# A change to a kernel

A Trainium2 kernel in Tile. Each change is traced through the code before it is run; then its result is given, and at the end why.

## The inputs

From the reference program:

~~~python
kernel_name = 'mk_gps_d2_gnn_r32_2c89e6'
~~~

The reference program's inputs, by name, type and shape:

~~~text
x: float32 [3125, 256]
src: int32 [53125]
dst: int32 [53125]
edge_type_64: int32 [53125]
edge_weight: float32 [53125]
L0_gnn_W: float32 [256, 256]
L0_gnn_b: float32 [256]
L0_mix_W_qkv: float32 [256, 768]
L0_mix_b_qkv: float32 [768]
L0_mix_W_out: float32 [256, 256]
L0_mix_b_out: float32 [256]
L0_ffn_router_w: float32 [32, 256]
L0_ffn_router_b: float32 [32]
L0_ffn_W1: float32 [32, 256, 64]
L0_ffn_b1: float32 [32, 64]
L0_ffn_W2: float32 [32, 64, 256]
L0_ffn_b2: float32 [32, 256]
L1_gnn_query_emb: float32 [256]
L1_gnn_Wq: float32 [256, 256]
L1_gnn_bq: float32 [256]
L1_gnn_Wk: float32 [256, 256]
L1_gnn_bk: float32 [256]
L1_gnn_Wv: float32 [256, 256]
L1_gnn_bv: float32 [256]
L1_gnn_rel_w: float32 [64, 64]
L1_gnn_Wo: float32 [256, 256]
L1_gnn_bo: float32 [256]
L1_gnn_gamma: float32 [256]
L1_gnn_beta: float32 [256]
L1_mix_W_qkv: float32 [256, 384]
L1_mix_W_out: float32 [128, 256]
L1_mix_b_out: float32 [256]
L1_ffn_W_gat: float32 [256, 16]
L1_ffn_att_src: float32 [4, 4]
L1_ffn_att_dst: float32 [4, 4]
L1_ffn_b_gat: float32 [16]
L1_ffn_ln_gamma: float32 [16]
L1_ffn_ln_beta: float32 [16]
L1_ffn_W1: float32 [4, 256, 512]
L1_ffn_b1: float32 [4, 512]
L1_ffn_W2: float32 [4, 512, 256]
L1_ffn_b2: float32 [4, 256]
L1_ffn_edge_index: int32 [2, 32768]
~~~

## The kernel

This version passes the check below. Parts that the changes do not touch are left out, as marked.

~~~python
import math
from contextlib import ExitStack
import numpy as np
import concourse.bacc as bacc
import concourse.bass as bass
import concourse.tile as tile
from concourse import mybir
from concourse.bass_utils import run_bass_kernel_spmd
from concourse.masks import make_identity
F32 = mybir.dt.float32
BF16 = mybir.dt.bfloat16
I32 = mybir.dt.int32
AF = mybir.ActivationFunctionType
OP = mybir.AluOpType
AX = mybir.AxisListType
PSUM = bass.MemoryType.PSUM
DRAM = bass.MemoryType.DRAM
P = 128
N = 3125
D = 256
KB = D // P
NT = 25
NP = NT * P
# ... lines 24 to 26 left out
C = 416
# ... lines 28 to 39 left out
SLOTS = [38, 25, 23, 22, 21, 20, 20, 19, 19, 18, 18, 17, 17, 17, 16, 16, 15, 15, 15, 14, 13, 13, 12, 11, 10]
# ... lines 41 to 47 left out
class Net:
    def __init__(self, ctx, tc, ins, out):
        self.tc, self.nc, self.a, self.out = tc, tc.nc, ins, out
        nc = self.nc
        self.const = const = ctx.enter_context(tc.tile_pool(name="const", bufs=1))
        self.dram = ctx.enter_context(tc.tile_pool(name="dram", bufs=1, space=DRAM))
        self.xs = const.tile([P, NT, D], F32, name="xs")
# ... lines 55 to 61 left out
        self.ident = const.tile([P, P], F32, name="ident")
# ... lines 63 to 71 left out
        self.before = const.tile([P, P], F32, name="before")
        nc.vector.tensor_scalar(self.before, self.iota, self.iotap, None, op0=OP.is_lt)
        self.ones = const.tile([P, P], F32, name="ones")
        nc.vector.memset(self.ones, 1.0)
        self.eps = const.tile([P, 2], F32, name="eps")
# ... lines 77 to 89 left out
    def layernorm(self, work, src, dst, rstd=None):
        nc = self.nc
        st = work.tile([P, 6], F32, name="ln_st")
        mv = work.tile([P, 2], F32, name="ln_mv")
        sd = work.tile([P, 2], F32, name="ln_sd")
# ... lines 95 to 99 left out
    def transpose_to(self, ps, src, dst):
        nc = self.nc
        pT = ps.tile([P, KB, P], F32, name="pT")
        for k in range(KB):
            nc.tensor.transpose(pT[:, k, :], src[:, k * P:(k + 1) * P], self.ident)
        nc.scalar.copy(dst, pT)
    def mm_rows(self, out, xT, w, bias=None):
# ... lines 107 to 145 left out
    def layer0(self):
# ... lines 147 to 150 left out
        with ExitStack() as ctx:
            big = ctx.enter_context(tc.tile_pool(name="l0_big", bufs=1))
            work = ctx.enter_context(tc.tile_pool(name="l0_work", bufs=3))
            xT = big.tile([P, KB, NP], F32, name="xT")
# ... lines 155 to 167 left out
            with tc.tile_pool(name="l0_ps1", bufs=2, space=PSUM) as ps:
                for t in range(NT):
                    xn = work.tile([P, D], F32, name="xn")
# ... lines 171 to 173 left out
                    py = ps.tile([P, D], F32, name="py")
# ... lines 175 to 180 left out
                    pw = ps.tile([P, D], F32, name="py")
# ... lines 182 to 185 left out
                pw = ps.tile([P, D], F32, name="py")
                self.mm_rows(pw[0:1], b_v.unsqueeze(2), w_o, b_o)
                nc.scalar.copy(b_vo, pw[0:1])
            with tc.tile_pool(name="l0_ps2", bufs=1, space=PSUM) as ps, \
# ... lines 190 to 192 left out
                for t in range(NT):
# ... lines 194 to 202 left out
                    st = work.tile([P, 2, 6], F32, name="mx_st")
                    mv = work.tile([P, 2, 2], F32, name="mx_mv")
# ... lines 205 to 208 left out
                    sd = work.tile([P, 3, 2], F32, name="mx_sd")
# ... lines 210 to 230 left out
                kv = big.tile([P, KB, D], F32, name="kv")
# ... lines 232 to 288 left out
                        at = ep.tile([P, D], F32, name="at", bufs=6)
                        nc.sync.dma_start(at, agg[k][t * P:(t + 1) * P, :])
                        nc.vector.tensor_add(self.xs[:, t, :], self.xs[:, t, :], at)
    def experts(self):
# ... lines 293 to 295 left out
        with ExitStack() as ctx:
            big = ctx.enter_context(tc.tile_pool(name="ex_big", bufs=1, reuse_waits="tile"))
            work = ctx.enter_context(tc.tile_pool(name="ex_work", bufs=3, reuse_waits="tile"))
# ... lines 299 to 306 left out
            xT = big.tile([P, KB, NP], F32, name="xT")
            lg = big.tile([P, NT, NE], F32, name="lg")
            oh = big.tile([P, NT, NE], F32, name="oh")
            ohT = big.tile([NE, NP], F32, name="ohT")
# ... lines 311 to 317 left out
            with tc.tile_pool(name="ex_ps1", bufs=2, space=PSUM, reuse_waits="tile") as ps:
                for t in range(NT):
                    xn = work.tile([P, D], F32, name="xn")
# ... lines 321 to 333 left out
                for a0 in range(0, NT, 4):
                    w = min(4, NT - a0)
                    pt = ps.tile([NE, 4, P], F32, name="pt")
# ... lines 337 to 341 left out
            with tc.tile_pool(name="ex_ps2", bufs=3, space=PSUM, reuse_waits="tile") as ps, \
                    tc.tile_pool(name="ex_h", bufs=1, reuse_waits="tile") as hp:
# ... lines 344 to 377 left out
    def segment_max(self, pool, ps, vals, first, dr, dstf, hi, lo, top):
        nc = self.nc
        for g in range(0, CB, 4):
# ... lines 381 to 398 left out
            pt = ps.tile([P, 4, NT, 5], F32, name="sm_pt")
# ... lines 400 to 415 left out
    def look_up(self, pool, ps, table, width, hi, ohr, out, g, n=4):
# ... lines 417 to 424 left out
    def layer1(self):
# ... lines 426 to 430 left out
        with ExitStack() as octx:
            keep = octx.enter_context(tc.tile_pool(name="l1_keep", bufs=1))
# ... lines 433 to 435 left out
            gam = self.load_row(keep, "gam", a["rel_gamma"], P)
# ... lines 437 to 455 left out
                xT = big.tile([P, KB, NP], F32, name="xT")
# ... lines 457 to 520 left out
            sc = keep.tile([P, C, 4], F32, name="sc")
            top = keep.tile([P, NT, 4], F32, name="top")
            nc.vector.memset(top, -BIG)
            with tc.tile_pool(name="l1_edge", bufs=2) as ep, \
                    tc.tile_pool(name="l1_ps3", bufs=2, space=PSUM) as ps:
# ... lines 526 to 594 left out
            with tc.tile_pool(name="l1_out", bufs=3) as work, \
                    tc.tile_pool(name="l1_ps5", bufs=2, space=PSUM) as ps:
                for t in range(NT):
# ... lines 598 to 612 left out
                    uT = work.tile([P, KB, P], F32, name="uT")
# ... lines 614 to 622 left out
    def routed(self):
# ... lines 624 to 627 left out
        with ExitStack() as octx:
            keep = octx.enter_context(tc.tile_pool(name="rt_keep", bufs=1))
            xT = keep.tile([P, KB, NP], F32, name="xT")
# ... lines 631 to 639 left out
            with ExitStack() as ctx:
# ... lines 641 to 657 left out
                with tc.tile_pool(name="rt_ps1", bufs=2, space=PSUM) as ps:
                    for t in range(NT):
                        xn = work.tile([P, D], F32, name="xn")
# ... lines 661 to 806 left out
class Fast(Net):
# ... lines 808 to 821 left out
    def mm_rows(self, out, xT, w, bias=None):
# ... lines 823 to 829 left out
    def prepare(self, ctx):
        tc, nc, a = self.tc, self.nc, self.a
        keep = ctx.enter_context(tc.tile_pool(name="pr_keep", bufs=1, reuse_waits="tile"))
# ... lines 833 to 844 left out
        self.later = keep.tile([3, 2], F32, name="later")
# ... lines 846 to 848 left out
        with ExitStack() as ctx:
            one = ctx.enter_context(tc.tile_pool(name="pr_one", bufs=1, reuse_waits="tile"))
            work = ctx.enter_context(tc.tile_pool(name="pr_work", bufs=4, reuse_waits="tile"))
            ps = ctx.enter_context(tc.tile_pool(name="pr_ps", bufs=1, space=PSUM, reuse_waits="tile"))
# ... lines 853 to 881 left out
            parts = one.tile([P, 5, NT + 1], BF16, name="parts")
# ... lines 883 to 916 left out
            slots = one.tile([P, NT], F32, name="slots")
# ... lines 918 to 935 left out
            for t in range(NT):
                xn = work.tile([P, D], F32, name="xn")
# ... lines 938 to 940 left out
    def ordered(self, one, ps, deg, parts, places=None):
# ... lines 942 to 953 left out
        NQ = 3
# ... lines 955 to 960 left out
        last = one.tile([P, NQ], F32, name="last")
        for q in range(NQ):
            ql = slice(q * Q * NT, (q + 1) * Q * NT)
            pt = ps.tile([P, 512], F32, name="g2a")
            pb = ps.tile([P, 512], F32, name="g2b")
            nc.tensor.matmul(pt[:, :Q * NT], onesb, oh[:, q * Q:(q + 1) * Q, :], start=True, stop=True)
            nc.tensor.matmul(pb[:, :Q * NT], since, oh[:, q * Q:(q + 1) * Q, :], start=True, stop=True)
            nc.vector.tensor_tensor_scan(flat[:, ql], pt[:, :Q * NT], nothing, carry, op0=OP.add, op1=OP.add)
            nc.vector.tensor_copy(last[:, q:q + 1], flat[:, (q + 1) * Q * NT - 1:(q + 1) * Q * NT])
            carry = last[:, q:q + 1]
# ... lines 971 to 975 left out
        rankf = places if places is not None else one.tile([P, 2, NT], F32, name="rankf")
# ... lines 977 to 986 left out
        for g in range(0, NT, G):
# ... lines 988 to 990 left out
            nc.vector.tensor_mul(
                what, hi[:, gs].unsqueeze(2).to_broadcast([P, G, NJ, NT]),
                parts[:, :, gs].rearrange("p j t -> p t j").unsqueeze(3).to_broadcast([P, G, NJ, NT]))
            for t in range(g, g + G):
                nc.tensor.matmul(placed, lo[:, t - g, :], what[:, t - g], start=(t == 0), stop=(t == NT - 1))
        at = one.tile([P, NJ, NT], F32, name="at")
        nc.vector.tensor_copy(at, placed)
        return at
    def sources(self, ctx):
        tc, nc, a = self.tc, self.nc, self.a
        B = 8
# ... lines 1002 to 1008 left out
        one = ctx.enter_context(tc.tile_pool(name="g2_one", bufs=1, reuse_waits="tile"))
        work = ctx.enter_context(tc.tile_pool(name="g2_work", bufs=2, reuse_waits="tile"))
        ps = ctx.enter_context(tc.tile_pool(name="g2_ps", bufs=1, space=PSUM, reuse_waits="tile"))
        dst = one.tile([P, C2], I32, name="dst2")
        slot = one.tile([P, C2], F32, name="slot2")
# ... lines 1014 to 1020 left out
        add = one.tile([P, NT, B + 1], F32, name="add2")
        nc.vector.memset(add, 0.0)
        on = one.tile([P, NT * (B + 1)], F32, name="on2")
        nc.vector.memset(on, 1.0)
        nc.vector.memset(on.rearrange("p (t c) -> p t c", t=NT)[:, :, 0:1], 0.0)
        yield
        for b in range(C2 // B):
# ... lines 1028 to 1030 left out
            part = work.tile([P, 2, B], I32, name="part2")
            nc.vector.tensor_scalar(part[:, 0], dst[:, bl], 7, None, op0=OP.logical_shift_right)
            nc.vector.tensor_scalar(part[:, 1], dst[:, bl], P - 1, None, op0=OP.bitwise_and)
            partf = work.tile([P, 3, B], F32, name="partf2")
            nc.vector.tensor_copy(partf[:, :2], part)
# ... lines 1036 to 1047 left out
            for i in range(0, B, 4):
                pt = ps.tile([P, 4, P], BF16, name="g2a")
                for j in range(4):
                    nc.tensor.transpose(pt[:, j, :], lo[:, i + j, :], self.identb)
                nc.scalar.copy(rw[:, i:i + 4], pt)
# ... lines 1053 to 1069 left out
            yield
# ... lines 1071 to 1074 left out
        nc.vector.tensor_scalar(over, slot, float(GS), None, op0=OP.is_ge)
        nc.vector.scalar_tensor_tensor(slot, dst, float(GS), slot, op0=OP.mult, op1=OP.add)
# ... lines 1077 to 1081 left out
    def source_order(self):
        tc, nc = self.tc, self.nc
        with tc.tile_pool(name="g2_end", bufs=1, reuse_waits="tile") as one,                 tc.tile_pool(name="g2_end_ps", bufs=1, space=PSUM, reuse_waits="tile") as ps:
            parts = one.tile([P, 5, NT], BF16, name="parts2")
            nc.vector.tensor_copy(parts[:, 0], self.iota[:, :NT])
            nc.vector.tensor_copy(parts[:, 1], self.iotap.to_broadcast([P, NT]))
            nc.vector.tensor_copy(parts[:, 2], self.deg2)
            nc.vector.tensor_copy(parts[:, 3:], self.place)
            at = self.ordered(one, ps, self.deg2, parts)
# ... lines 1091 to 1102 left out
    def source_lists(self):
# ... lines 1104 to 1106 left out
        after = mybir.DependencyInfo(mybir.DependencyClass.NoSync, mybir.DependencyReason.DATA)
        done = []
        for c in range(C2):
# ... lines 1110 to 1119 left out
            done.append(ins)
        self.last_scatters = done[-NCH:]
    def neighbours(self):
# ... lines 1123 to 1126 left out
        for t in range(NT):
            if SLOTS2[t]:
# ... lines 1129 to 1133 left out
                for to in self.last_scatters:
                    tc.add_manual_dep(ins.ins, to.name, wait, reason="the last scatters")
                self.nbrs.append(nb)
    def edges_of(self, t):
        nc = self.nc
        S = SLOTS[t]
# ... lines 1140 to 1151 left out
        S2 = S + S % 2
        typ = self.slotted.tile([P, S2], F32, name=f"typ{t}")
# ... lines 1154 to 1156 left out
        nc.vector.tensor_copy(typ, e3[:, 1, :S2])
# ... lines 1158 to 1162 left out
        self.voids.append(void)
        self.srcs.append(src)
        self.typs.append(typ)
        self.wts.append(wt)
    def relations(self, ctx):
        nc, a = self.nc, self.a
        HD, NR = 64, 64
        keep = ctx.enter_context(self.tc.tile_pool(name="rel_keep", bufs=1, side="right", reuse_waits="tile"))
# ... lines 1171 to 1182 left out
    def selectors(self, pool):
        nc = self.nc
        HD = 64
        S = max(SLOTS) + max(SLOTS) % 2
        self.sel = pool.tile([S, S, HD], BF16, name="sel")
        nc.vector.tensor_tensor(self.sel, self.iota[:S, :S].unsqueeze(2).to_broadcast([S, S, HD]),
                                self.iotap[:S].unsqueeze(2).to_broadcast([S, S, HD]), op=OP.is_equal)
        self.mod = pool.tile([P, 1], F32, name="mod")
        nc.vector.tensor_scalar(self.mod, self.iotap, float(HD), -float(HD), op0=OP.is_ge, op1=OP.mult)
        nc.vector.tensor_add(self.mod, self.mod, self.iotap)
# ... lines 1193 to 1199 stand in the diff
        return typT
# ... lines 1201 to 1207 stand in the diff
        ohT = pool.tile([P, 4, P], BF16, name="ohT", bufs=3)
        nc.vector.tensor_scalar(ohT[:, :n // 2], pt[:, :n // 2], self.mod, None, op0=OP.is_equal)
        return ohT
    def relation_rows(self, ps, t, ohT, g):
        nc = self.nc
        HD = 64
        n = min(8, SLOTS[t] + SLOTS[t] % 2 - g)
        pr = ps.tile([P, 8, HD], F32, name="pr", bufs=2)
        for i in range(n // 2):
            for k in range(3):
                nc.tensor.matmul(pr[:, 2 * i:2 * i + 2, :], ohT[:, i, :], self.relb[:, k],
                                 start=(k == 0), stop=(k == 2))
        return pr
    def slots(self, t, ep, eps, w_y):
        nc = self.nc
        S = SLOTS[t]
# ... lines 1224 to 1238 left out
        both = eps.tile([P, 2, D], F32, name="sums", bufs=2)
        for k in range(KB):
            nc.tensor.transpose(both[:, 0, k * P:(k + 1) * P], acc[:, k * P:(k + 1) * P], self.ident)
        nc.scalar.copy(aT, both[:, 0].rearrange("p (k n) -> p k n", k=KB))
        pg = both[:, 1]
        self.mm_rows(pg, aT, w_y)
        nc.vector.tensor_add(self.xs[:, t, :], self.xs[:, t, :], pg)
    def first_mixer(self, ctx, q2T, nq, kvo):
        tc, nc, a = self.tc, self.nc, self.a
        big = ctx.enter_context(tc.tile_pool(name="mx_big", bufs=1, reuse_waits="tile"))
        work = ctx.enter_context(tc.tile_pool(name="mx_work", bufs=3, reuse_waits="tile"))
        ps = ctx.enter_context(tc.tile_pool(name="mx_ps", bufs=1, space=PSUM, reuse_waits="tile"))
# ... lines 1251 to 1261 left out
        for c in range(KB):
            pw = ps.tile([P, D], F32, name="pqv")
            self.mm_rows(pw, w_vT[:, :, c * P:(c + 1) * P], w_o)
            nc.scalar.copy(w_vo[:, c, :], pw)
# ... lines 1266 to 1271 left out
        nc.scalar.copy(b_vo, pw[0:3])
# ... lines 1273 to 1276 left out
        for t in range(NT):
            r = rows(t)
            cols = slice(t * P, (t + 1) * P)
            xn = work.tile([P, D], F32, name="xn")
            self.layernorm(work, self.xs[:, t, :], xn)
            xT = work.tile([P, KB, P], F32, name="xT", bufs=2)
            self.transpose_to(ps, xn, xT)
# ... lines 1284 to 1289 left out
            nc.vector.tensor_add(self.xs[:, t, :], self.xs[:, t, :], pvo)
            st = work.tile([P, 2, 6], F32, name="mx_st")
            mv = work.tile([P, 2, 2], F32, name="mx_mv")
            nc.vector.bn_stats(st[:, 0, :], pq)
            nc.vector.bn_stats(st[:, 1, :], pkv[:, 0:D])
            for k in range(2):
                nc.vector.bn_aggr(mv[:, k, :], st[:, k, :])
            sd = work.tile([P, 3, 2], F32, name="mx_sd")
            nc.scalar.activation(sd[:, 0, :], mv[:, :, 1], AF.Sqrt, bias=self.eps[:, 1:2],
                                 scale=float(D))
            nc.vector.reciprocal(sd[:, 1, :], sd[:, 0, :])
            nc.vector.scalar_tensor_tensor(sd[:, 2, :], mv[:, :, 0], -1.0, sd[:, 1, :],
# ... lines 1302 to 1306 left out
            nc.scalar.activation(q2, pq, AF.Square, bias=sd[:, 2, 0:1], scale=sd[:, 1, 0:1])
            nc.scalar.activation(k2, pkv[:, 0:D], AF.Square, bias=sd[:, 2, 1:2],
                                 scale=sd[:, 1, 1:2])
            nc.scalar.copy(v, pkv[:, D:])
# ... lines 1311 to 1317 left out
        kv = big.tile([P, KB, D], F32, name="kv")
# ... lines 1319 to 1323 left out
        nc.scalar.activation(cn, csum, AF.Sqrt)
        nc.vector.tensor_scalar_max(cn, cn, 1e-12)
        nc.vector.reciprocal(cn, cn)
# ... lines 1327 to 1336 left out
        nc.scalar.activation(nq, nq, AF.Sqrt)
        nc.vector.tensor_scalar_max(nq, nq, 1e-12)
        nc.vector.reciprocal(nq, nq)
        nc.vector.tensor_scalar(nq, nq, 1.0 / math.sqrt(N), None, op0=OP.mult)
    def front(self, q2T, qT, kvtab, own):
# ... lines 1342 to 1344 left out
        with ExitStack() as ctx:
            big = ctx.enter_context(tc.tile_pool(name="l0_big", bufs=1, reuse_waits="tile"))
            ep = ctx.enter_context(tc.tile_pool(name="l0_edge", bufs=2, reuse_waits="tile"))
            eps = ctx.enter_context(tc.tile_pool(name="l0_eps", bufs=1, space=PSUM, reuse_waits="tile"))
# ... lines 1349 to 1352 left out
            for t in range(NT):
                nc.gpsimd.indirect_dma_start(
                    out=self.xs[:, t, :], out_offset=None, in_=a["x"],
                    in_offset=bass.IndirectOffsetOnAxis(ap=self.pidx[:, t:t + 1], axis=0))
            counted = self.sources(ctx)
            next(counted)
            with ExitStack() as mctx:
                self.first_mixer(mctx, q2T, nq, kvo)
            fb = ctx.enter_context(tc.tile_pool(name="ff_big", bufs=1, reuse_waits="tile"))
            fw = ctx.enter_context(tc.tile_pool(name="ff_work", bufs=2, reuse_waits="tile"))
            ps = ctx.enter_context(tc.tile_pool(name="ff_ps", bufs=1, space=PSUM, reuse_waits="tile"))
# ... lines 1364 to 1389 left out
            for w, n, n1, name in ((w_kv, 2 * D, 2 * D, "rel_bkv"), (w_qm, D, D + P, "rel_bq")):
# ... lines 1391 to 1399 left out
                biases.append(self.terms(fb, name, row))
            b_kv, b_qm = biases
            def chosen(ts, xT):
# ... lines 1403 to 1405 left out
                for j, t in enumerate(ts):
# ... lines 1407 to 1409 left out
                    nc.vector.scalar_tensor_tensor(self.xs[:, t, :], po, nq[:, t:t + 1],
                                                   self.xs[:, t, :], op0=OP.mult, op1=OP.add)
                    xn = fw.tile([P, D], F32, name="xn")
                    self.layernorm(fw, self.xs[:, t, :], xn)
                    self.transpose_to(ps, xn, xT[:, :, cols])
                    pl = ps.tile([P, NE], F32, name="pT")
# ... lines 1416 to 1424 left out
                ohT = fw.tile([NE, 512], F32, name="ohT", bufs=1)
                offT = fw.tile([NE, 512], BF16, name="offT", bufs=1)
                pt = ps.tile([NE, 4, P], F32, name="pT")
                for j in range(w):
                    nc.tensor.transpose(pt[:, j, :], oh[:, j, :], self.ident)
                nc.scalar.copy(ohT[:, :w * P].rearrange("e (j p) -> e j p", p=P), pt[:, :w, :])
                nc.vector.tensor_scalar(offT[:, :w * P], ohT[:, :w * P], -1.0, None, op0=OP.add)
                return ohT, offT
            def experts(ts, xT, ohT, offT):
                w = len(ts)
                n = w * P
                pos = [ps.tile([P, 2, D], F32, name="po", bufs=2) for _ in range((w + 1) // 2)]
                for j in range(w):
                    nc.tensor.matmul(pos[j // 2][:, j % 2], ohT[:, j * P:(j + 1) * P], b2,
                                     start=(j % 2 == 0), stop=False)
                for m in range(M):
# ... lines 1441 to 1446 left out
                    nc.scalar.activation(h[:, :n], ph[:, :n], AF.Relu, bias=b1[:, m:m + 1])
# ... lines 1448 to 1450 left out
                for j, t in enumerate(ts):
                    nc.vector.scalar_tensor_tensor(self.xs[:, t, :], pos[j // 2][:, j % 2], 0.0,
                                                   self.xs[:, t, :], op0=OP.max, op1=OP.add)
# ... lines 1454 to 1457 left out
            def projections(ts):
                n0, n = ts[0] * P, len(ts) * P
                xT = fw.tile([P, KB, 512], F32, name="xT")
                vm = fw.tile([P, 4, P], F32, name="vm", bufs=1)
                for j, t in enumerate(ts):
                    xq = fw.tile([P, 2 * D], F32, name="xq")
                    self.layernorm(fw, self.xs[:, t, :], xq[:, D:])
                    cols = slice(j * P, (j + 1) * P)
                    self.transpose_to(ps, xq[:, D:], xT[:, :, cols])
# ... lines 1467 to 1470 left out
                    kv = fw.tile([P, 2 * D], F32, name="kv")
                    nc.scalar.copy(kv[:, :D], pkv[:, :D])
                    nc.vector.tensor_copy(kv[:, D:], pkv[:, D:])
                    nc.scalar.activation(xq[:, :D], pqm[:, 0:D], AF.Copy, scale=64 ** -0.5)
                    nc.vector.tensor_copy(vm[:, j, :], pqm[:, D:])
                    self.stored.append(nc.gpsimd.indirect_dma_start(
                        out=kvtab[:, :], in_=kv, in_offset=None,
                        out_offset=bass.IndirectOffsetOnAxis(ap=self.pid[:, t:t + 1], axis=0)).ins)
                    nc.sync.dma_start(own[t * P:(t + 1) * P, :], xq)
# ... lines 1480 to 1482 left out
                nc.scalar.copy(qT[:, n0:n0 + n], pk[:, :n])
# ... lines 1484 to 1494 left out
                nc.scalar.activation(ek[:, :r], pk[:, :r], AF.Exp, bias=m[:, 0:1], accum_out=m[:, 1:2])
                pe = ps.tile([P, 4, P], F32, name="pT")
                ekT = fw.tile([P, 4, P], F32, name="h", bufs=3)
                for j in range(len(ts)):
                    nc.tensor.transpose(pe[:rows(ts[j]), j, :], ek[:, j * P:j * P + rows(ts[j])], self.ident)
                if ts[-1] == NT - 1:
                    nc.scalar.copy(ekT[:LAST, 0], pe[:LAST, 0])
                else:
                    nc.scalar.copy(ekT, pe)
                pc = ps.tile([P, P], F32, name="ph")
                for j, t in enumerate(ts):
# ... lines 1506 to 1515 left out
            for t0 in range(0, NT, 4):
                ts = range(t0, min(t0 + 4, NT))
                for t in ts:
                    self.slots(t, ep, eps, w_y)
                    for _ in range(2):
                        next(counted, None)
                xT = fw.tile([P, KB, 512], F32, name="xT")
                ohT, offT = chosen(ts, xT)
                experts(ts, xT, ohT, offT)
                projections(ts)
    def layers(self):
# ... lines 1527 to 1531 left out
        with ExitStack() as octx:
            self.slotted = octx.enter_context(tc.tile_pool(name="slotted", bufs=1, reuse_waits="tile"))
            mix = octx.enter_context(tc.tile_pool(name="l1_mix", bufs=1, side="right", reuse_waits="tile"))
# ... lines 1535 to 1543 left out
            with ExitStack() as mctx:
                one = mctx.enter_context(tc.tile_pool(name="l1_q2", bufs=1, side="right", reuse_waits="tile"))
# ... lines 1546 to 1549 left out
                with tc.tile_pool(name="l1_ctx", bufs=1, side="right", reuse_waits="tile") as cp, \
                        tc.tile_pool(name="l1_ps2", bufs=1, space=PSUM, reuse_waits="tile") as ps:
# ... lines 1552 to 1557 left out
                    nc.vector.reciprocal(den, self.den1)
                    pc = ps.tile([P, P], F32, name="pk")
                    nc.tensor.transpose(pc, ctx, self.ident)
                    ctxT = cp.tile([P, P], F32, name="ctxT")
                    nc.vector.tensor_copy(ctxT, pc)
                    pcw = ps.tile([P, D], F32, name="pk")
                    nc.tensor.matmul(pcw, ctxT, w_mo, start=True, stop=True)
                    nc.vector.tensor_scalar(cw, pcw, den, None, op0=OP.mult)
            keep = octx.enter_context(tc.tile_pool(name="l1_keep", bufs=1, reuse_waits="tile"))
            w_o = self.load_kb(keep, "w_o", a["rel_wo"])
# ... lines 1568 to 1587 stand in the diff
                            rr = self.relation_rows(ps, t, ohT, g)
                            if g + 8 < S:
                                ohT = self.relation_one_hots(ep, ps, t, typT, g + 8)
                        r0 = g % 8
                        kv = ep.tile([P, 4, 2 * D], F32, name="kv", bufs=14)
                        groups.append((g, n, kv))
                        for j in range(n):
                            nc.gpsimd.indirect_dma_start(
                                out=kv[:, j, :], out_offset=None, in_=kvtab[:, :],
                                in_offset=bass.IndirectOffsetOnAxis(ap=self.srcs[t][:, g + j:g + j + 1],
                                                                    axis=0))
                        k = kv[:, :n, :D]
                        k4 = k.rearrange("p j (h d) -> p j h d", d=HD)
                        nc.vector.tensor_tensor(
# ... lines 1602 to 1607 stand in the diff
                    m = ep.tile([P, 2, 4], F32, name="m")
                    nc.vector.tensor_reduce(m[:, 0, :], s4, axis=AX.X, op=OP.max)
# ... lines 1610 to 1622 stand in the diff
                            v = kv[:, j, D:]
                            if j == 3 and g % 8 == 0:
                                v4 = v.rearrange("p (h d) -> p h d", d=HD)
                                nc.vector.tensor_mul(v4, v4, sc[:, s, :].unsqueeze(2).to_broadcast([P, 4, HD]))
                            else:
                                for h in range(4):
# ... lines 1629 to 1649 stand in the diff
                    nc.scalar.dma_start(att[:, j, :], row_bcast(a[n], P))
                self.htab = self.dram.tile([NP + 1, 20], F32, name="htab")
                none = keep.tile([1, 20], F32, name="none")
# ... lines 1653 to 1680 stand in the diff
                    for i, t in enumerate(ts):
                        ins = nc.gpsimd.indirect_dma_start(
                            out=self.htab[:NP, :], in_=hx[:, i, :], in_offset=None,
                            out_offset=bass.IndirectOffsetOnAxis(ap=self.pid[:, t:t + 1], axis=0)).ins
# ... lines 1685 to 1725 stand in the diff
        with tc.If(bad < 1) as cmp:
            self.routed_by_slots()
        with cmp.Else():
            for t in range(NT):
                nc.gpsimd.indirect_dma_start(
                    out=self.xtab[:, :], in_=self.xs[:, t, :], in_offset=None,
                    out_offset=bass.IndirectOffsetOnAxis(ap=self.pid[:, t:t + 1], axis=0))
            for t0 in range(0, NT, 5):
                nc.sync.dma_start(self.xs[:, t0:t0 + 5, :],
# ... lines 1735 to 1737 left out
    def finish(self):
        pass
    def routed_by_slots(self):
# ... lines 1741 to 1744 left out
        free = [t for t in range(NT) if not SLOTS2[t]]
        busy = [t for t in range(NT) if SLOTS2[t]]
        with ExitStack() as ctx:
            keep = ctx.enter_context(tc.tile_pool(name="rt_keep", bufs=1, reuse_waits="tile"))
            work = ctx.enter_context(tc.tile_pool(name="rt_work", bufs=3, reuse_waits="tile"))
            ps = ctx.enter_context(tc.tile_pool(name="rt_ps", bufs=1, space=PSUM, reuse_waits="tile"))
            ctx.enter_context(tc.manual_schedule(
                engines={mybir.EngineType.Activation, mybir.EngineType.DVE}))
            hx = keep.tile([P, NT, 24], F32, name="hx")
            for t in free + busy:
# ... lines 1755 to 1769 left out
            for j, n in enumerate(("gat_asrc", "gat_adst", "gat_b", "gat_gamma", "gat_beta")):
# ... lines 1771 to 1781 left out
            def neighbours(t):
                S = SLOTS2[t]
# ... lines 1784 to 1789 left out
            def attend(t, ed, agg):
                S = SLOTS2[t]
# ... lines 1792 to 1808 left out
            def gates(ts, agg):
# ... lines 1810 to 1817 left out
                nc.vector.reciprocal(den, den)
# ... lines 1819 to 1829 left out
                nc.scalar.activation(s[:, :, 2], s[:, :, 1], AF.Sqrt, bias=self.eps[:, 0:1], scale=1.0 / 16)
                nc.vector.reciprocal(s[:, :, 3], s[:, :, 2])
# ... lines 1832 to 1851 left out
                nc.vector.reciprocal(s[:, :, 4], s[:, :, 4])
# ... lines 1853 to 1859 left out
                for i, t in enumerate(ts):
# ... lines 1861 to 1863 left out
            order = free + busy
            steps = []
            now = 1.25 * NT + 4
            for i in range(0, len(free), 5):
                steps.append((now, free[i:i + 5], None))
            for i in range(0, len(busy), 4):
                for t in busy[i:i + 4]:
                    now += 1.25 * SLOTS2[t]
                    steps.append((now, busy[i:i + 4], t))
# ... lines 1873 to 1877 left out
            def step():
                _, ts, t = steps.pop(0)
                if t is None:
# ... lines 1881 to 1888 left out
            def hidden(ts, xT, e):
                w = len(ts) * P
                h = work.tile([P, M, 512], F32, name="h")
                for m in range(M):
# ... lines 1893 to 1896 left out
                    nc.scalar.activation(h[:, m, :w], ph[:, :w], AF.Gelu, bias=b1[:, e, m:m + 1])
                return h
            def outs(ts, hs, e0):
                for j, t in enumerate(ts):
# ... lines 1901 to 1906 left out
                    if t < NF:
                        nc.scalar.copy(f[:, t, e0:e0 + 2, :], po)
                        continue
                    if steps or len(done) == 0:
                        while steps:
                            step()
                        nc.vector.tensor_copy(gate, placed)
                        done.append(True)
# ... lines 1915 to 1918 left out
                    for _ in range(2):
                        if late:
                            kept(late.pop(0))
            def add(t, e, val):
                nc.vector.scalar_tensor_tensor(self.xs[:, t, :], val, gate[:, t, e:e + 1], self.xs[:, t, :],
                                               op0=OP.mult, op1=OP.add)
            def put(t):
                r = rows(t)
                ins = nc.gpsimd.indirect_dma_start(
                    out=self.out[:, :], in_=self.xs[:r, t, :], in_offset=None,
# ... lines 1929 to 1932 left out
                puts.append(t)
# ... lines 1934 to 1945 left out
            last = None
            for t0 in range(0, NT, 4):
                ts = range(t0, min(t0 + 4, NT))
                w = len(ts)
                xT = work.tile([P, 4, KB, P], F32, name="xT", bufs=2)
                nc.sync.dma_start(xT[:, :w], self.normed[t0:t0 + w].rearrange("t p k n -> p t k n"))
                for e0 in (0, 2):
                    hs = []
                    for e in (e0, e0 + 1):
                        while steps and steps[0][0] + 8 < clock:
                            step()
                        hs.append(hidden(ts, xT, e))
                        clock += 2.4 * w
                        if e == e0 and last:
                            outs(*last)
                            last = None
                    clock += 4.6 * w
                    last = ts, hs, e0
            outs(*last)
            while late:
# ... lines 1966 to 2016 left out
def run(net):
    with net.tc.tile_pool(name="lists", bufs=1, reuse_waits="tile") as net.lists:
# ... lines 2019 to 2043 left out
~~~

## The check

Each version is built for the chip and then run in the instruction-level simulator with its race detector on. The run must end, and the outputs must be finite and agree with the reference within bounds. A version can fail by a data race, a semaphore race, a deadlock, NaN or inf, wrong values, a read of memory that it has not written, or a refusal by the build. The simulator fills memory that was never written with NaN and refuses most reads of bytes that still belong to an earlier tile. Tile gives a tile its slot at its first write; tiles of one tag take their slots in the order in which the code first writes them, while other ready work may be reordered; a deadlock over slots is found when the kernel is built.

## Change 1, to the kernel above

~~~diff
--- before.py
+++ after.py
@@ -1193,7 +1193,7 @@
     def types_by_slot(self, pool, ps, t):
         nc = self.nc
         S2 = SLOTS[t] + SLOTS[t] % 2
-        pt = ps.tile([S2, P], F32, name="pT")
+        pt = ps.tile([S2, P], F32, name="pS")
         nc.tensor.transpose(pt, self.typs[t], self.ident)
         typT = pool.tile([S2, P], BF16, name="typT")
         nc.vector.tensor_copy(typT, pt)
@@ -1201,7 +1201,7 @@
     def relation_one_hots(self, pool, ps, t, typT, g):
         nc = self.nc
         n = min(8, SLOTS[t] + SLOTS[t] % 2 - g)
-        pt = ps.tile([P, 4, P], F32, name="pT")
+        pt = ps.tile([P, 4, P], F32, name="pS")
         for i in range(n // 2):
             nc.tensor.matmul(pt[:, i], self.sel[:typT.shape[0], g + 2 * i:g + 2 * i + 2, :].rearrange("s i r -> s (i r)"),
                              typT, start=True, stop=True)
@@ -1568,20 +1568,22 @@
             b_o = self.load_terms(keep, keep, "b_o", a["rel_bo"])
             gam = self.load_row(keep, "gam", a["rel_gamma"], P)
             S0 = max(SLOTS)
-            with tc.tile_pool(name="l1_edge", bufs=2, reuse_waits="tile") as ep, \
-                    tc.tile_pool(name="l1_ps3", bufs=1, space=PSUM, reuse_waits="tile") as ps:
+            with ExitStack() as ctx3:
+                ep = ctx3.enter_context(tc.tile_pool(name="l1_edge", bufs=2, reuse_waits="tile"))
+                ps = ctx3.enter_context(tc.tile_pool(name="l1_ps3", bufs=1, space=PSUM, reuse_waits="tile"))
                 self.selectors(keep)
-                def ready(t):
-                    xq = ep.tile([P, 2 * D], F32, name="xq", bufs=3)
+                qs = ps.tile([P, 2, D], F32, name="q")
+                def ready(t, out):
+                    xq = ep.tile([P, 2 * D], F32, name="xq", bufs=4)
                     nc.sync.dma_start(xq, own[t * P:(t + 1) * P, :])
-                    q = ps.tile([P, D], F32, name="q", bufs=2)
-                    nc.scalar.copy(q, xq[:, :D])
+                    yield
+                    nc.scalar.copy(qs[:, t % 2], xq[:, :D])
                     typT = self.types_by_slot(ep, ps, t)
-                    return xq, q, typT, self.relation_one_hots(ep, ps, t, typT, 0)
-                def scores(t, xq, q, typT, ohT):
+                    yield
+                    out.extend((xq, typT, self.relation_one_hots(ep, ps, t, typT, 0)))
+                def scores(t, xq, typT, ohT, sc, groups):
                     S = SLOTS[t]
-                    sc = ep.tile([P, S0, 4], F32, name="sc", bufs=3)
-                    groups = []
+                    q = qs[:, t % 2]
                     for g in range(0, S, 4):
                         n = min(4, S - g)
                         if g % 8 == 0:
@@ -1602,6 +1604,7 @@
                             k4, k4, rr[:, r0:r0 + n].unsqueeze(2).to_broadcast([P, n, 4, HD]), op=OP.add)
                         nc.vector.tensor_mul(k, k, q[:, None, :].to_broadcast([P, n, D]))
                         nc.vector.tensor_reduce(sc[:, g:g + n, :], k4, axis=AX.X, op=OP.add)
+                        yield
                     s4 = sc[:, :S].rearrange("p s h -> p h s")
                     nc.vector.tensor_tensor(s4, s4, self.voids[t][:, None, :].to_broadcast([P, 4, S]),
                                             op=OP.add)
@@ -1610,13 +1613,12 @@
                     nc.vector.tensor_tensor(sc[:, :S], sc[:, :S], m[:, 0:1, :].to_broadcast([P, S, 4]),
                                             op=OP.subtract)
                     nc.scalar.activation(sc[:, :S], sc[:, :S], AF.Exp)
+                    yield
                     nc.vector.tensor_reduce(m[:, 0, :], s4, axis=AX.X, op=OP.add)
                     nc.vector.reciprocal(m[:, 1, :], m[:, 0, :])
                     nc.vector.tensor_tensor(sc[:, :S], sc[:, :S], m[:, 1:2, :].to_broadcast([P, S, 4]),
                                             op=OP.mult)
-                    return sc, groups
-                def values(t, xq, sc, groups):
-                    pu = ps.tile([P, D], F32, name="pu", bufs=2)
+                def values(t, sc, groups, pu):
                     for g, n, kv in groups:
                         for j in range(n):
                             s = g + j
@@ -1629,21 +1631,27 @@
                                     nc.scalar.activation(v[:, h * HD:(h + 1) * HD], v[:, h * HD:(h + 1) * HD],
                                                          AF.Copy, scale=sc[:, s, h:h + 1])
                             nc.tensor.matmul(pu, self.ident, v, start=(s == 0), stop=(s == SLOTS[t] - 1))
-                    return pu
+                        yield
                 def project(t, xq, pu, z, mv):
                     u = ep.tile([P, D], F32, name="u")
                     nc.scalar.copy(u, pu)
+                    pT = ps.tile([P, KB, P], F32, name="pT")
+                    for k in range(KB):
+                        nc.tensor.transpose(pT[:, k, :], u[:, k * P:(k + 1) * P], self.ident)
+                    yield
                     uT = ep.tile([P, KB, P], F32, name="uT")
-                    self.transpose_to(ps, u, uT)
+                    nc.scalar.copy(uT, pT)
                     pz = ps.tile([P, 2, D], F32, name="pz")
                     self.mm_rows(pz[:, 0], uT, w_o, b_o)
                     nc.tensor.matmul(pz[:, 1], qT[:, t * P:(t + 1) * P], cw, start=True, stop=False)
                     nc.tensor.matmul(pz[:, 1], self.ones3, b_mo, start=False, stop=True)
+                    yield
                     nc.vector.tensor_add(z, xq[:, D:], pz[:, 0])
                     nc.vector.tensor_add(self.xs[:, t, :], self.xs[:, t, :], pz[:, 1])
                     st = ep.tile([P, 6], F32, name="ln_st")
                     nc.vector.bn_stats(st, z)
                     nc.vector.bn_aggr(mv, st)
+                    yield
                 w_g = self.load_kb(keep, "w_g", a["gat_w"])
                 att = keep.tile([P, 2, 16], F32, name="att")
                 for j, n in enumerate(("gat_asrc", "gat_adst")):
@@ -1653,28 +1661,45 @@
                 nc.vector.memset(none, 0.0)
                 nc.vector.memset(none[:, 16:], -BIG)
                 nc.scalar.dma_start(self.htab[NP:NP + 1, :], none)
-                def router_rows(ts):
+                def norms(ts, z, mv):
                     n, t0 = len(ts), ts[0]
+                    sd = ep.tile([P, 2, 5], F32, name="ln_sd")
+                    nc.scalar.activation(sd[:, 0, :n], mv[:, :n, 1], AF.Sqrt, bias=self.eps[:, 0:1])
+                    yield
+                    nc.vector.reciprocal(sd[:, 1, :n], sd[:, 0, :n])
                     st = ep.tile([P, 5, 6], F32, name="rr_st")
-                    mv = ep.tile([P, 5, 2], F32, name="rr_mv")
-                    sd = ep.tile([P, 2, 5], F32, name="rr_sd")
+                    mv2 = ep.tile([P, 5, 2], F32, name="rr_mv")
+                    sd2 = ep.tile([P, 2, 5], F32, name="rr_sd")
                     for i, t in enumerate(ts):
+                        nc.vector.scalar_tensor_tensor(z[:, i, :], z[:, i, :], mv[:, i, 0:1], gam,
+                                                       op0=OP.subtract, op1=OP.mult)
+                        nc.vector.scalar_tensor_tensor(self.xs[:, t, :], z[:, i, :], sd[:, 1, i:i + 1],
+                                                       self.xs[:, t, :], op0=OP.mult, op1=OP.add)
                         nc.vector.bn_stats(st[:, i, :], self.xs[:, t, :])
-                        nc.vector.bn_aggr(mv[:, i, :], st[:, i, :])
-                    nc.scalar.activation(sd[:, 0, :n], mv[:, :n, 1], AF.Sqrt, bias=self.eps[:, 0:1])
-                    nc.vector.reciprocal(sd[:, 1, :n], sd[:, 0, :n])
+                        nc.vector.bn_aggr(mv2[:, i, :], st[:, i, :])
+                        if i % 2:
+                            yield
+                    nc.scalar.activation(sd2[:, 0, :n], mv2[:, :n, 1], AF.Sqrt, bias=self.eps[:, 0:1])
+                    yield
+                    nc.vector.reciprocal(sd2[:, 1, :n], sd2[:, 0, :n])
                     hx = ep.tile([P, 5, 20], F32, name="hx")
                     tmp = ep.tile([P, 5, 16], F32, name="rr_tmp")
                     for i, t in enumerate(ts):
                         xn = ep.tile([P, D], F32, name="xn")
-                        nc.vector.tensor_scalar(xn, self.xs[:, t, :], mv[:, i, 0:1], sd[:, 1, i:i + 1],
+                        nc.vector.tensor_scalar(xn, self.xs[:, t, :], mv2[:, i, 0:1], sd2[:, 1, i:i + 1],
                                                 op0=OP.subtract, op1=OP.mult)
+                        pT = ps.tile([P, KB, P], F32, name="pT")
+                        for k in range(KB):
+                            nc.tensor.transpose(pT[:, k, :], xn[:, k * P:(k + 1) * P], self.ident)
+                        yield
                         xT = ep.tile([P, KB, P], F32, name="uT")
-                        self.transpose_to(ps, xn, xT)
+                        nc.scalar.copy(xT, pT)
                         ph = ps.tile([P, 16], F32, name="pz")
                         self.mm_rows(ph, xT, w_g)
                         nc.sync.dma_start(self.normed[t], xT)
+                        yield
                         nc.scalar.copy(hx[:, i, :16], ph)
+                    yield
                     nc.vector.tensor_mul(tmp[:, :n], hx[:, :n, :16], att[:, 0:1, :].to_broadcast([P, n, 16]))
                     nc.vector.tensor_reduce(hx[:, :n, 16:], tmp[:, :n].rearrange("p t (h e) -> p t h e", e=4),
                                             axis=AX.X, op=OP.add)
@@ -1685,41 +1710,67 @@
                         if t:
                             tc.declare_no_dep(ins, group="htab", reason="other nodes")
                         tc.add_to_no_dep_group("htab", ins)
-                def norms(ts, z, mv):
-                    n = len(ts)
-                    sd = ep.tile([P, 2, 5], F32, name="ln_sd")
-                    nc.scalar.activation(sd[:, 0, :n], mv[:, :n, 1], AF.Sqrt, bias=self.eps[:, 0:1])
-                    nc.vector.reciprocal(sd[:, 1, :n], sd[:, 0, :n])
-                    for i, t in enumerate(ts):
-                        nc.vector.scalar_tensor_tensor(z[:, i, :], z[:, i, :], mv[:, i, 0:1], gam,
-                                                       op0=OP.subtract, op1=OP.mult)
-                        nc.vector.scalar_tensor_tensor(self.xs[:, t, :], z[:, i, :], sd[:, 1, i:i + 1],
-                                                       self.xs[:, t, :], op0=OP.mult, op1=OP.add)
-                last = None
-                z = mv = None
+                    yield
                 parts = [range(a0, b0) for a0, b0 in zip((0, 5, 10, 15, 20, 23), (5, 10, 15, 20, 23, 25))]
-                this = ready(0)
-                for t in range(NT + 1):
-                    now = None
+                todo = []
+                def behind(n):
+                    while todo and n:
+                        if next(todo[0], todo) is todo:
+                            todo.pop(0)
+                        else:
+                            n -= 1
+                def projected(t, xq, pu):
+                    part = next(p for p in parts if t in p)
+                    i = t - part[0]
+                    if i == 0:
+                        made[:] = [ep.tile([P, 5, D], F32, name="z"), ep.tile([P, 5, 2], F32, name="ln_mv")]
+                    z, mv = made
+                    todo.append(project(t, xq, pu, z[:, i, :], mv[:, i, :]))
+                    if t == part[-1]:
+                        todo.append(norms(part, z, mv))
+                made = []
+                ctx3.enter_context(tc.manual_schedule(
+                    engines={mybir.EngineType.Activation, mybir.EngineType.DVE}))
+                this = []
+                for _ in ready(0, this):
+                    pass
+                vals = None
+                for t in range(NT):
                     if t == 4:
                         self.neighbours()
-                    if t < NT:
-                        xq = this[0]
-                        sc, groups = scores(t, *this)
-                        if t + 1 < NT:
-                            this = ready(t + 1)
-                        now = t, xq, values(t, xq, sc, groups)
-                    if last:
-                        part = next(p for p in parts if last[0] in p)
-                        i = last[0] - part[0]
-                        if i == 0:
-                            z = ep.tile([P, 5, D], F32, name="z")
-                            mv = ep.tile([P, 5, 2], F32, name="ln_mv")
-                        project(last[0], last[1], last[2], z[:, i, :], mv[:, i, :])
-                        if last[0] == part[-1]:
-                            norms(part, z, mv)
-                            router_rows(part)
-                    last = now
+                    sc = ep.tile([P, S0, 4], F32, name="sc", bufs=3)
+                    groups = []
+                    n = -(-SLOTS[t] // 4)
+                    later = []
+                    soon = ready(t + 1, later) if t + 1 < NT else iter(())
+                    steps = scores(t, *this, sc, groups)
+                    left = 0 if vals is None else len(vals[2])
+                    for i in range(n):
+                        next(steps)
+                        if i == 0 and vals is not None:
+                            for _ in vals[5]:
+                                pass
+                        for _ in range(-(-left // (n - i))):
+                            next(vals[4])
+                            left -= 1
+                        if i >= 1:
+                            next(soon, None)
+                        behind(2 if len(todo) > 1 else 1)
+                    for _ in soon:
+                        pass
+                    next(steps)
+                    if vals is not None:
+                        projected(vals[0], vals[1], vals[3])
+                    pu = ps.tile([P, D], F32, name="pu", bufs=2)
+                    vals = t, this[0], groups, pu, values(t, sc, groups, pu), steps
+                    this = later
+                behind(2)
+                for _ in vals[5]:
+                    pass
+                for _ in vals[4]:
+                    behind(1)
+                projected(vals[0], vals[1], vals[3])
+                behind(-1)
     def routed(self):
         tc, nc, a = self.tc, self.nc, self.a
         bad = nc.values_load(self.flag2, min_val=0, max_val=P)
~~~

### Trace

**1. The hunks, in order.**
- `types_by_slot` and `relation_one_hots`: PSUM tag `pT` becomes `pS`.
- Pools: `ep` and `ps` are entered on `ctx3`. One tile `qs` [P,2,D] replaces the two-buffer `q`. `xq` goes from 3 to 4 buffers. `ready` becomes a generator.
- `scores` and `values` become generators. `sc`, `groups` and `pu` are made by the caller.
- `project` becomes a generator with 3 yields and an inlined transpose in tag `pT`.
- `norms` absorbs `router_rows` and is a generator. New names are `mv2` and `sd2`.
- Driver: a `todo` list, `behind(n)`, and `manual_schedule` over Activation and DVE. The loop interleaves scores of t, values of t-1, ready of t+1, and lagging projections.

**2. PSUM space.** Per partition: `pS` 4·128·4 = 2048 B, 1 bank; `pr` 8·64·4 = 2048 B, 2 buffers, 2 banks; `q` 2·256·4 = 2048 B, 1 bank; `pu` padded to a bank, 2 banks; `pT` 1; `pz` 1. The sum is 8 of the 8 banks that the Trainium skill's PSUM page gives. It fits.

**3. One bank for both q halves.** ACT writes `qs[:, t % 2]` for t+1 while DVE reads the other half. That page makes two engines in one bank × quadrant a collision. Both halves belong to the single tile `qs`, so Tile's bank-level tracking orders the pair. `nc.scalar.copy(qs[:, t % 2], xq[:, :D])` writes each half before `scores` of that t reads it.

**4. Do the generators run to the end?** Each t calls `next(steps)` n = ceil(S/4) times, then once more to reach the yield after Exp. The reciprocal tail runs under `for _ in vals[5]` at i = 0 of the next t, before `next(vals[4])` reads `sc`. At i = n-1 the count `-(-left // 1)` empties `left`, so all groups of t-1 are consumed before `projected`. `ready` needs three resumptions; `for _ in soon` finishes any left over, so `later` is filled before `this = later`.

**5. kv slots.** t=0 holds 10 tiles. t=1 has n=7: one new gather makes 11, then two groups are consumed per trip. The total stays under 14 in written order.

**6. Lag of the projections.** `project` has yields after the transposes (1), after the `pz` matmuls (2) and after `bn_aggr` (3). `xq[:, D:]` is read between yields 2 and 3. `norms` for five tiles has 1 + 2 + 1 + 10 + 1 + 1 = 16 yields. `project(t)` joins `todo` at the end of trip t+1. `xq` for t+4 is loaded in trip t+3 at i=1 and needs the slot of `xq` t. Question: is `project(t)` always far enough along by then?

**7. First part.** n per t is 10, 7, 6, 6, 6, then 5 for t=5..13, 4 for t=14..21, and 3 for t=22..24.
- Trips 2 to 5 each finish one projection. At the end of trip 5, `todo` is [p4, N0].
- Trip 6: i0 gives p4 yields 1, 2; i1 gives p4 yield 3 and N0 yield 1; i2..i4 give N0 yields 2 to 4. 12 remain and p5 joins.
- Trip 7: 5 × 2 = 10, so 2 remain. p6 joins.
- Trip 8: i0 takes N0's last two. i1 issues the load of xq(9), then p5 yields 1, 2. i2 issues the ACT copy of xq(9), then p5 yield 3.

xq(9) needs the slot of xq(5), which is still unread when the load is written. The reader is the DVE add before p5 yield 3. Its inputs need the ACT copies `u` and `uT`, both written at i1, ahead of the ACT copy of xq(9) at i2. No later ACT instruction is needed, so there is a delay and no cycle.

**8. Middle.** Trip 8 leaves p6 spent, and p7 joins. Trip 9 does p7; trip 10 does p8. p9 and N1 join after trip 10. Trips 11 to 13 repeat 6 to 8 with n=5. Trip 14 (n=4) does p12, and trip 15 does p13. At its end `todo` is [p14, N2].

**9. Third part, with n=4.**
- Trip 16: i0 p14 yields 1, 2; i1 p14 yield 3 and N2 yield 1; i2 and i3 N2 yields 2 and 3. 13 remain. p15 joins.
- Trip 17: 4 × 2 = 8, so 5 remain. p16 joins.
- Trip 18: i0 leaves 3. At i1 `ready(19)` writes the load of xq(19), then 1 remains. At i2 `ready(19)` writes ACT `nc.scalar.copy(qs[:, t % 2], xq[:, :D])`; only then does `behind(2)` take N2's last yield, pop it and run p15 to yield 1, with ACT `nc.scalar.copy(u, pu)`. At i3 come ACT `nc.scalar.copy(uT, pT)`, the `pz` matmuls and the DVE add.

**10. Does this close a cycle?** At that load the four slots hold xq(15), xq(16), xq(17) and xq(18). p15, p16 and p17 have not read theirs, and trip 18's own projection is later still. The earliest slot to free is xq(15)'s.
- The load of xq(19) waits for `nc.vector.tensor_add(z, xq[:, D:], pz[:, 0])` of p15.
- That add waits for `self.mm_rows(pz[:, 0], uT, w_o, b_o)`, hence for the ACT copies `uT` and `u` of p15.
- Both stand behind the ACT copy of xq(19), and `manual_schedule` names Activation, so ACT keeps the written order.
- The ACT copy of xq(19) waits for the load of xq(19).

The cycle is closed by slots and ACT order, whatever the timing. Without a fixed ACT order the copies `u` and `uT` could go first; the `manual_schedule` line rules that out.

**11. Remaining places.** `pu` of 17 is first written in trip 18 at i0 and waits for p15's `u` copy, which lies behind the same block. `z`, `ln_mv`, `u`, `uT`, `hx` and `xn` are used only inside `todo`, which runs serially, so two buffers suffice. `mv2` and `sd2` are written before they are read. PSUM operands go only to ACT, DVE and PE.

**12. Forecast.** The riskiest value hazards, the shared q bank and the deferred softmax tail, are closed by steps 3 and 4. The xq ring is one trip too short once n falls to 4 while a five-tile `norms` sits ahead of p15. The slot wait for xq(19) should be found unsatisfiable when the kernel is built. What remains uncertain is how strictly `manual_schedule` holds ACT's order.

Verdict before the run: it deadlocks (chance of passing: 7 in 100).

### Result

The version deadlocked.

~~~text
DeadlockException: Deadlock detected!
Tile xq_15827 (needed by I-15828, InstDMACopy from kernel.py::1578) is waiting for a slot of tag 'xq' (without tag= or offset=, a tile's tag is its name) of pool 'l1_edge' (bufs=4); all of that tag's slots are held by xq_14944, xq_15137, xq_15358, xq_15592.
Tile kv_16301 (needed by I-16304, InstDMACopy from kernel.py::1597) is waiting for a slot of tag 'kv' (without tag= or offset=, a tile's tag is its name) of pool 'l1_edge' (bufs=14); all of that tag's slots are held by kv_15507, kv_15556, kv_15619, kv_15669, kv_15743, kv_15791, kv_15849, kv_15909, kv_15983, kv_16032, kv_16090, kv_16136, kv_16199, kv_16248.
Tile pu_15721 (needed by I-15766, InstMatmult from kernel.py::1633) is waiting for a slot of tag 'pu' (without tag= or offset=, a tile's tag is its name) of pool 'l1_ps3' (bufs=2); all of that tag's slots are held by pu_15251, pu_15485.
Tile pS_15977 (needed by I-15978, InstMatmult from kernel.py::1206) is waiting for a slot of tag 'pS' (without tag= or offset=, a tile's tag is its name) of pool 'l1_ps3' (bufs=1); all of that tag's slots are held by pS_15937.
If the tiles on a line above must be live at the same time, raise bufs= for their tag or give some of them another tag.
  line 2086, in kernel: with tile.TileContext(nc) as tc, ExitStack() as ctx:
~~~

## Trying a fix

Step 10 found it: `xq_15827` is xq(19), and its four holders, `xq_14944` to `xq_15592`, are xq(15) to xq(18). `pu_15721` waits likewise on p15's `u` copy. `behind` must advance faster; xq(24) would meet the same wait behind N3.

~~~diff
--- before.py
+++ after.py
@@ -1756,5 +1756,5 @@
                         if i >= 1:
                             next(soon, None)
-                        behind(2 if len(todo) > 1 else 1)
+                        behind(3 if len(todo) > 1 else 1)
                     for _ in soon:
                         pass
~~~

N2 has 11 yields left after trip 16 and ends in trip 17, so p15's add precedes xq(19)'s load. N3 has 11 after trip 21 and 2 after trip 22; p20's add comes at i1 of trip 23, before the ACT copy of xq(24) at i2. No SBUF or PSUM is added. The remaining risk is a fault the deadlock hid, or a scheduler order not visible in the printed lines. Chance of passing: 85 in 100.

The patched version passed the check.

The patched version passed, so the new written order removes the slot cycle; it was not run on a chip. That supports the count for xq(19). The forecast for xq(24) follows from the printed yields, and no run showed it separately. The patch cures the fault and gives up some spreading of deferred work over trips. A fifth `xq` buffer is another place, untried, whose SBUF room the printed lines do not show.

## Why change 1 failed

A tile waits for a slot until the last use of the tile that held it; the message states the wait. An engine kept in written order must therefore not have an instruction that needs the new tile ahead of one that the old tile's last use needs. That ACT is so kept is taken from the `engines` argument of `manual_schedule`, and it fits both runs. Before the change, each projection ran whole in the next trip, and the printed lines show no `manual_schedule` around this loop.

On a chip. The build stops while the instructions are being ordered, so no program exists and nothing reaches a chip.

The trace in hindsight. The verdict before the run was right. Steps 9 and 10 decided it, and they hold.

Step 5 is false in "then two groups are consumed per trip": in t=1 the counts are 2, 2, 2, 1, 1, 1, 1. The peak of 11 stands. The 14 `kv` tiles in the message fit trips 17 to 20 after the block.

Step 10 took ACT's fixed order from the `manual_schedule` line, whose body is not printed. The deadlock and the pass of the patched version, which changes only how far `behind` advances, both support it against the doubt in step 12.

To carry over. When deferred work drains through one FIFO while an engine keeps written order, count the yields at every trip size. On each engine so kept, check that the instructions that the last use of a ring's oldest slot waits for, and that use itself if it is on that engine, are written before any instruction there that needs the slot's next tile, directly or through others. A last use on another engine may be written later, as step 7 shows for xq(5).
